# A change to a kernel

A Trainium2 kernel in raw Bass. Each change is traced through the code before it is run; then its result is given, and at the end why.

## The inputs

From the reference program:

~~~python
kernel_name = 'mk_adj_preln_d4_adj_r2_9d6167'
~~~

The reference program's inputs, by name, type and shape:

~~~text
x: float32 [4096, 128]
adj: float32 [4096, 4096]
L0_gnn_t: float32 [1]
L0_gnn_alpha: float32 [1]
L0_gnn_W: float32 [128, 128]
L0_gnn_b: float32 [128]
L1_gnn_ff0_w: float32 [2, 128, 128]
L1_gnn_ff1_w: float32 [2, 128, 128]
L1_gnn_attn_w: float32 [2, 256]
L1_gnn_g1: float32 [128]
L1_gnn_b1: float32 [128]
L1_gnn_g2: float32 [128]
L1_gnn_b2: float32 [128]
L2_gnn_cmt_weight: float32 [4096]
L2_gnn_W: float32 [128, 128]
L2_gnn_a: float32 [256]
~~~

## The kernel

This version passes the check below. Parts that the changes do not touch are left out, as marked.

~~~python
from contextlib import ExitStack
import concourse.bass as bass
from concourse import mybir
P = 128
ALU = mybir.AluOpType
ACT = mybir.ActivationFunctionType
F32 = mybir.dt.float32
U8 = mybir.dt.uint8
AX_X = mybir.AxisListType.X
EPS = 1e-5
class Steps:
    def __init__(self, eng, sem):
        self.eng, self.sem, self.done, self.extra = eng, sem, 0, None
    def mark(self, ins):
        ins.then_inc(self.sem, 1)
        self.done += 1
    def wait(self):
        self.eng.wait_ge(self.sem, self.done if self.extra is None else self.extra + self.done)
    def then(self, ins):
        self.mark(ins)
        self.wait()
    def enter(self, turn, per_turn):
        self.start, self.per_turn, self.extra = self.done, per_turn, turn * per_turn
    def leave(self, turns):
        assert self.done - self.start == self.per_turn, (self.done - self.start, self.per_turn)
        self.done, self.extra = self.start + self.per_turn * turns, None
def graph_layers(nc, x, adj, adj_t, diag, alpha, w0_t, bias0, ff0, ff0_t, ff1_t, attn, g1, b1, g2, b2,
                 w2, w2_t, a2, out, inputs1):
    N, D = x.shape
    T = N // P
    Q = 4
    S = T // Q
    QC = S * P
    DW = D + 1
    PW = D + 4
    HEADS = 2
    BANK = 512
    NB = (S + 2) // 3
    HALF = S // 2
    FIRST = 8
    RING, IDLE, SUMS, MASK = 0, 4, 5, 6
    HOMES = [0, 1, 2, 3, IDLE, MASK + 3, MASK + 4, MASK + 5, MASK + 6, MASK + 7, 0, 1, 2, 3, IDLE, SUMS, MASK + 6, MASK + 7,
             0, 1, 2, 3, IDLE, SUMS, 0, 1, 2, 3, IDLE, SUMS, 0, 1]
    DEEP = 32
    EDGE = (2, 3, 0, 1)
    EB = len(EDGE)
# ... lines 47 to 53 stand in the diff
            return ctx.enter_context(nc.sbuf_tensor(name, shape, dt))
        def sem(name):
            return ctx.enter_context(nc.semaphore(name))
        mask = sb("mask", [P, T * N], U8)
        X = sb("X", [P, T, D])
        G = sb("G", [P, 2, T, DW])
        ring = sb("ring", [P, 5, QC])
        U = sb("U", [P, S * DW])
        V = sb("V", [P, S, D])
        ident = sb("ident", [P, P])
# ... lines 64 to 69 stand in the diff
        score2 = sb("score2", [P, T, 2])
        norms = sb("norms", [P, 4, T])
        stats = sb("stats", [P, S, 6])
        mean = sb("mean", [P, S])
        parts = sb("parts", [P, 3, S])
        var = sb("var", [P, S])
        dev = sb("dev", [P, S])
        scale = sb("scale", [P, S])
        shift = sb("shift", [P, S])
        cols = sb("cols", [P, 32])
        rq = sb("rq", [P, S])
        inv = sb("inv", [P, S])
        zero = sb("zero", [P, S])
        centre = ring[:, 0, 0:P]
        E = [ring[:, i, :] for i in range(EB)]
        spare = ring[:, 4, :]
        w0T = spare[:, 0:D]
        turned_rows = spare[0:T, 0:P]
        added, added_t = ring[:, 0, :], ring[:, 1, :]
        part_turned = ring[:, 3, :]
        gather, col_part = ring[:, 2, 0:P], ring[:, 2, P:P + 32]
        folded = ring[:, 2, P + 32:P + 64]
        bias0_b = spare[:, D:2 * D]
        back_w = [spare[:, 2 * D + h * DW:2 * D + (h + 1) * DW] for h in range(HEADS)]
        o = 2 * D + HEADS * DW
        qcol = spare[:, o:o + 4]
        o += 4
        ff0raw = [spare[:, o + h * D:o + (1 + h) * D] for h in range(HEADS)]
        affine = ff0raw[1]
        w2raw = spare[:, o + 2 * D:o + 3 * D]
        dot_w = [w0T] + [spare[:, o + i * D:o + (i + 1) * D] for i in range(3)]
        proj2 = spare[:, o:o + D + 2]
        mean2 = spare[:, o + D + 2:o + 2 * D + 2]
        v_second = spare[:, o + 3 * D + 2 * S:o + 3 * D + 2 * S + T]
        fold, later = [spare[:, o + 3 * D + i * S:o + 3 * D + (i + 1) * S] for i in range(2)]
        stream3 = mask[:, 0:DEEP * QC * 4].bitcast(F32).rearrange("p (s c) -> p s c", c=QC)
        stream0 = mask[:, (Q - 1) * T * QC:].bitcast(F32).rearrange("p (s c) -> p s c", c=QC)
        U3 = U[:, :].rearrange("p (s d) -> p s d", d=DW)
# ... lines 108 to 114 stand in the diff
        sfall = hpart[0]
        seen = cols[:, 25:26]
        first_top, fall, vfix, wfix = [cols[:, i:i + 1] for i in range(26, 30)]
        warm = {ACT.Sqrt: cols[:, 30:31], ACT.Exp: cols[:, 31:32]}
        acc = ctx.enter_context(nc.psum_tensor("acc", [P, NB, BANK], F32))
        turn = ctx.enter_context(nc.psum_tensor("turn", [P, 2 * BANK], F32))
        mix = ctx.enter_context(nc.psum_tensor("mix", [P, NB, BANK], F32))
        mixed = mix[:, 0:2, :].rearrange("p b c -> p (b c)")
        mixed3 = mixed.rearrange("p (s d) -> p s d", d=D)
        one = mix[:, 2, 0:P]
        U2 = U[:, 0:QC].rearrange("p (c i) -> p c i", c=2)
        acc2 = acc[:, 0:2, :]
        SLOPE = {1: 0.01, 2: 0.01, 3: 0.2}
        rank = {1: score1[:, :, 0], 2: score1[:, :, 1], 3: score2[:, :, 0]}
        row = {1: score1[:, :, 2], 2: score1[:, :, 3], 3: score2[:, :, 1]}
        EARLY = T - S
        early_top = {1: 1, 3: 4}
        late_top = {1: 2, 2: 3, 3: 5}
        kept_rows = {1: 2, 3: 4}
        def idle(g, part):
            return G[:, g, part * S:(part + 1) * S, :].rearrange("p s d -> p (s d)")[:, 0:QC]
        rows_home = {(1, 0): idle(0, 0), (1, 1): idle(0, 3), (1, 2): idle(0, 2), (1, 3): idle(0, 3),
                     (2, 0): idle(1, 0), (2, 1): idle(1, 1), (2, 2): idle(1, 2), (2, 3): idle(1, 3),
# ... lines 138 to 143 stand in the diff
            return idle(1, q)
        x_first, centre_made = sem("x_first"), sem("centre_made")
        xt_kept, x_centred = sem("xt_kept"), sem("x_centred")
        x_loaded = [sem(f"x_loaded{q}") for q in range(Q)]
        w0_loaded, weights_loaded, w2_loaded = sem("w0_loaded"), sem("weights_loaded"), sem("w2_loaded")
        saved, back, stored = sem("saved"), sem("back"), sem("stored")
        last_made, last_summed = sem("last_made"), sem("last_summed")
        deep_loaded = [sem(f"deep_loaded{i}") for i in range(DEEP)]
        first_loaded = [sem(f"first_loaded{i}") for i in range(FIRST)]
        consts_made, dve_step = sem("consts_made"), sem("dve_step")
        own_kept, own_back = sem("own_kept"), sem("own_back")
# ... lines 155 to 161 stand in the diff
        dots_written, dots_loaded = sem("dots_written"), sem("dots_loaded")
        f_turned, f_wide, f_projected, f_placed = sem("f_turned"), sem("f_wide"), sem("f_projected"), sem("f_placed")
        top_placed, top_spread, bias_made, row_shifted = sem("top_placed"), sem("top_spread"), sem("bias_made"), sem("row_shifted")
        rq_shifted, fix_made = sem("rq_shifted"), sem("fix_made")
        v_made, w_made, r_made = sem("v_made"), sem("w_made"), sem("r_made")
        g_scaled = [sem(f"g_scaled{part}") for part in range(Q)]
        half_summed, mean_ready, mean_spread, mean_kept = sem("half_summed"), sem("mean_ready"), sem("mean_spread"), sem("mean_kept")
        fall_made, fold_made, fixed_v, fixed_w = sem("fall_made"), sem("fold_made"), sem("fixed_v"), sem("fixed_w")
        acc_paused = [sem(f"acc_paused{b}") for b in range(NB - 1)]
        acc_scaled = sem("acc_scaled")
        rows_turned, rows_ready, rows_written = sem("rows_turned"), sem("rows_ready"), sem("rows_written")
        rows_loaded = {at: sem(f"rows_loaded{at[0]}{at[1]}") for at in rows_home if at not in ((1, 0), (3, 0))}
        raw_written, raw_loaded, rows_kept = sem("raw_written"), sem("raw_loaded"), sem("rows_kept")
        mask_made, slot_used, e_made, e_used, deep_used = sem("mask_made"), sem("slot_used"), sem("e_made"), sem("e_used"), sem("deep_used")
        acc_summed = [sem(f"acc_summed{b}") for b in range(NB)]
        acc_taken = sem("acc_taken")
        own_made = sem("own_made")
        inv_ready, divided = sem("inv_ready"), sem("divided")
        post_done = sem("post_done")
        n_var, n_dev, n_scale, n_norm = sem("n_var"), sem("n_dev"), sem("n_scale"), sem("n_norm")
        n_turned, n_wide, ff_done, exp_made, half_made = sem("n_turned"), sem("n_wide"), sem("ff_done"), sem("exp_made"), sem("half_made")
        elu_made = sem("elu_made")
        small_turned, blocks_moved = sem("small_turned"), sem("blocks_moved")
        tile_added, col_summed, col_gathered, sums_turned = sem("tile_added"), sem("col_summed"), sem("col_gathered"), sem("sums_turned")
        block = ctx.enter_context(nc.Block())
        def fixed(v):
            return isinstance(v, int)
        def span(t, start, n):
            return t[:, start:start + n] if fixed(start) else t[:, bass.ds(start, n)]
        def edges(h, q):
            first = fixed(q) and q == 0
            if h == 1 and first:
                return [E[2], E[3], idle(0, SPARE), E[0], E[1]]
            if h == 3:
                return [E[0], E[1], idle(0, SPARE), E[2], E[3]] if first else [E[2], E[3], E[0], E[1]]
# ... lines 197 to 228 left out
        def tile0(q, k):
# ... lines 230 to 232 left out
            return ring[:, home, :] if home < IDLE else idle(1, Q - 1) if home == IDLE else U[:, 0:QC] if home == SUMS \
                else stream0[:, home - MASK, :]
        def last_in(home, before=T):
# ... lines 236 to 249 left out
        def quarters(eng, first, last, body, steps=None, per_turn=0):
            with eng.Fori(first, last + 1) as q:
                if steps:
                    steps.enter(q - first if first else q, per_turn)
                body(q)
            if steps:
                steps.leave(last + 1 - first)
# ... lines 257 to 260 left out
        def _(sp):
# ... lines 262 to 319 left out
            def write_raw(h):
                sp.wait_ge(f_placed, (Q if h == 1 else 2 * Q) + 1)
                sp.dma_start(raw_rows[fixes[h] - 1].rearrange("(s p) -> p s", p=P), row[h][:, 0:S],
                             allow_slow_non_contiguous=True).then_inc(raw_written, 16)
            def load_raw(h, home):
                sp.wait_ge(raw_written, 16 * fixes[h])
                sp.dma_start(home, raw_rows[fixes[h] - 1].partition_broadcast(P)).then_inc(raw_loaded, 16)
# ... lines 327 to 336 left out
            sp.wait_ge(f_placed, 2 * Q - 1)
            sp.dma_start(proj2[:, 0:D], w2).then_inc(w2_loaded, 16)
# ... lines 339 to 342 left out
            def load_rows(h, q):
                sp.dma_start(rows_home[h, q], given_rows[h - 1, q * QC:(q + 1) * QC].partition_broadcast(P))\
# ... lines 345 to 373 left out
            for q in range(1, Q):
                return_own(q - 1)
                if q == Q - 1:
                    sp.wait_ge(e_used, (2 * Q - 1) * (T - 1) + S)
                    load_raw(3, rows_home[3, 0])
                bring_back(q)
                if q == 1:
                    write_raw(3)
            return_own(Q - 1)
            sp.wait_ge(*all_summed(2, Q - 1))
            load_raw(3, late_home[3])
            write_rows(3)
            sp.wait_ge(*all_summed(2, Q - 1))
            load_rows(3, 1)
            sp.wait_ge(*all_summed(3, 0))
            load_rows(3, 2)
            sp.wait_ge(e_made, (2 * Q + 1) * T)
            load_rows(3, 3)
            layer3(0)
            quarters(sp, 1, Q - 1, layer3)
            for i, some in enumerate(LAST):
                sp.wait_ge(last_made, i + 1)
                sp.dma_start(out.rearrange("(t p) d -> p t d", p=P)[:, (Q - 1) * S:, :][:, some, :], V[:, some, :])\
                    .then_inc(stored, 16)
            sp.wait_ge(stored, 16 * (Q - 1 + len(LAST)))
        @block.gpsimd
        def _(pool):
            nc.gpsimd.memset(ident[:, :], 0.0).then_inc(consts_made, 1)
            pool.wait_ge(consts_made, 1)
# ... lines 403 to 417 stand in the diff
            pool.dma_start(w0T, dot_rows[0:P].partition_broadcast(P)).then_inc(dots_loaded, 16)
            pool.dma_start(spare[:, o:o + 3 * D], dot_rows[P:4 * P].partition_broadcast(P)).then_inc(dots_loaded, 16)
        @block.tensor
        def _(pe):
            def products(before, k, lhs, g, done, fix, some=range(S), narrow_after=False):
                for s in some:
                    b = s // 3
                    if fix and k == EARLY and s % 3 == 0:
                        pe.wait_ge(acc_scaled, 2 + b + 1)
                    if k == 0 and s % 3 == 0 and before is not None:
                        pe.wait_ge(acc_taken, before + (min(b, 1) if narrow_after else b) + 1)
                    mm = pe.matmul(acc[:, b, (s % 3) * DW:(s % 3) * DW + DW], lhs[:, s * P:(s + 1) * P], g,
                                   start=(k == 0 and s % 3 == 0), stop=(k == T - 1), skip_group_check=True)
                    if k == T - 1 and (s % 3 == 2 or s == S - 1):
                        mm.then_inc(acc_summed[b], 1)
                    elif s == S - 1:
                        mm.then_inc(done, 1)
                    elif fix and k == EARLY - 1 and s % 3 == 2:
                        mm.then_inc(acc_paused[b], 1)
            def wide_products(before, k, moving, g, used, fix):
                for c in range(2):
                    if fix and k == EARLY:
                        pe.wait_ge(acc_scaled, c + 1)
                    if k == 0:
                        pe.wait_ge(acc_taken, before + c + 1)
                    mm = pe.matmul(acc[:, c, :], g, moving[:, c * BANK:(c + 1) * BANK], start=(k == 0), stop=(k == T - 1),
                                   skip_group_check=True)
                    if k == T - 1:
                        mm.then_inc(acc_summed[c], 1)
                    elif c == 1:
                        mm.then_inc(used, 1)
                    elif fix and k == EARLY - 1:
                        mm.then_inc(acc_paused[0], 1)
            def spread(col, dst):
                return pe.transpose(dst, col.broadcast_to([P, P]), ident[:, :])
            def turn_v():
                for s in range(S):
                    mm = pe.transpose(turn[:, s * P:(s + 1) * P], V[:, s, :], ident[:, :])
                return mm
            def feed(h, p, weights, wide, spreads, posts):
                at = p if h == 0 else Q if h == 1 else p - 2 * Q + 1
                def turned():
                    pe.wait_ge(f_norm, p + 1)
                    wait(pe, rows_kept, spreads)
                    if h == 1:
                        for s in range(S):
                            mm = pe.transpose(turn[:, s * P:(s + 1) * P], G[:, 1, (p - Q) * S + s, 0:P], ident[:, :])
                    else:
                        mm = turn_v()
                    mm.then_inc(f_turned, 1)
                def project():
                    pe.wait_ge(f_wide, at + 1)
                    wait(pe, f_placed, p if h < 3 else p - Q)
                    wait(pe, post_done, posts)
                    for s in range(S):
                        dst = mix[:, 0, s * 4:s * 4 + 4] if h == 1 else mix[:, s // 3, (s % 3) * PW:(s % 3) * PW + wide]
                        turned_part = kept_turned(p - 3 * Q)[:, s * P:(s + 1) * P] if set_aside(h, p) else U[:, s * P:(s + 1) * P]
                        mm = pe.matmul(dst, turned_part, weights, start=True, stop=True, skip_group_check=True)
                    mm.then_inc(f_projected, 1)
                return turned, project
            def post1(h, q, spreads, feeds):
                j = q + h * Q
                def sums_back():
# ... lines 481 to 485 left out
                    for s in range(S):
                        mm = pe.matmul(mix[:, s // 3, (s % 3) * DW:(s % 3) * DW + DW], U[:, s * P:(s + 1) * P], back_w[h],
                                       start=True, stop=True, skip_group_check=True)
                    mm.then_inc(rows_back, 1)
# ... lines 490 to 493 left out
                def apply():
                    pe.wait_ge(n_wide, j + 1)
                    pe.wait_ge(f_placed, feeds)
                    for s in range(S):
                        mm = pe.matmul(mixed[:, s * P:(s + 1) * P], U[:, s * P:(s + 1) * P], ff1T[:, h, :],
                                       start=True, stop=True, skip_group_check=True)
                    mm.then_inc(ff_done, 1)
                return (sums_back, apply) if h == 0 or q < Q - 2 else (sums_back, turned, apply)
            def spread_top(i):
                pe.wait_ge(top_placed, i)
                spread(top, one).then_inc(top_spread, 1)
            def run(h, q, hooks):
                n = q + h * Q
                for k in range(T):
                    if h == 0:
                        pe.wait_ge(*loaded0(q, k))
                        if fixed(q) and q == 0 and k < S:
                            if k < HALF - 1:
                                pe.wait_ge(h_placed, k + 1)
                            elif k <= HALF:
                                pe.wait_ge(f_norm if k < HALF else f_placed, 1)
                        elif fixed(q) and q == 0 and k % S == 0:
                            pe.wait_ge(f_placed, k // S + 1)
                        lhs, used = tile0(q, k), slot_used
                    elif h == 4:
                        pe.wait_ge(*deep(q, k))
                        if fixed(q) and q == 0 and k % S == 0:
                            pe.wait_ge(f_norm, 4 * Q + k // S + 1)
                        lhs, used = stream3[:, k % DEEP, :], deep_used
                    else:
                        pe.wait_ge(e_made, (n - Q) * T + k + 1)
                        if fixed(q) and q == 0 and k % S == 0:
                            if h == 2:
                                pe.wait_ge(f_norm, 2 * Q + k // S + 1)
                            else:
                                pe.wait_ge(g_scaled[k // S], fixes[h])
                        lhs, used = edges(h, q)[k % len(edges(h, q))], e_used
                        if k == 0 and h != 2 and not (fixed(q) and q == 0):
                            pe.wait_ge(fixed_v, fixes[h])
                    fix = fixes[h] if h in fixes and fixed(q) and q == 0 else 0
                    before = None if fixed(n) and n == 0 else taken(h, q - 1) if not (fixed(q) and q == 0) else taken(h - 1, Q - 1)
                    if h in (1, 2, 4):
                        wide_products(before, k, lhs, G[:, h % 2, k, 0:P], used, fix)
                    else:
                        products(before, k, lhs, G[:, h % 2, k, :], used, fix, narrow_after=fixed(n) and n == 3 * Q)
                    if k in hooks:
                        hooks[k]()
            nothing = nc.const_aps.tensor(0.0, (P, P), F32)
            for i in range(WARM):
                pe.matmul(one, nothing, nothing, start=True, stop=True, skip_group_check=True)
            pe.wait_ge(consts_made, 2)
            for half in range(2):
                pe.wait_ge(x_loaded[0] if half else x_first, 16)
                for s in range(half * HALF, (half + 1) * HALF):
                    mm = pe.transpose(turn[:, s * P:(s + 1) * P], X[:, s, :], ident[:, :])
                mm.then_inc(f_turned if half else h_turned, 1)
            pe.wait_ge(centre_made, 1)
            for half in range(2):
                pe.wait_ge(xt_kept, half + 1)
                pe.matmul(turn[:, half * BANK:(half + 1) * BANK], centre, U[:, half * BANK:(half + 1) * BANK],
                          start=True, stop=True, skip_group_check=True).then_inc(x_centred, 1)
            pe.wait_ge(w0_loaded, 16)
            own = [feed(0, p, w0T, D, 0, 0) for p in range(Q)]
            for half in range(2):
                pe.wait_ge(f_wide if half else h_wide, 1)
# ... lines 559 to 574 stand in the diff
                    .then_inc(back_summed, 1)
            run(0, 1, {3: turn_weights_back})
            for q in range(2, Q - 1):
                run(0, q, {})
            run(0, Q - 1, {23: lambda: spread_top(early_top[1])})
            def turn_rows(h):
                pe.wait_ge(r_made, h)
                pe.transpose(mix[0:T, 2, 0:P], row[h], ident[:, :]).then_inc(rows_turned, 1)
            def stage1(q, more={}):
                m = kept_rows[1]
                if fixed(q) and q == 0:
                    own = feed(1, 2 * Q - 1, qcol, 4, 1, Q)
                    ks = [17, 18, 19, 23, 25]
                    run(1, q, at(ks, own + (lambda: spread_top(late_top[1]),
                                            lambda: turn_rows(1), lambda: (pe.wait_ge(rows_ready, 1), spread_top(late_top[2])))))
                else:
                    ks = [1, 23]
                    run(1, q, beside(at(ks, post1(0, q - 1, m, 2 * Q)), more))
            stage1(0)
            stage1(1, {26: lambda: turn_rows(2)})
            pe.wait_ge(rows_ready, 2)
            quarters(pe, 2, Q - 1, stage1)
            def stage2(q):
                m = kept_rows[1]
                if fixed(q) and q == 0:
                    ks = [0, 21]
                    run(2, q, at(ks, post1(0, Q - 1, m, 2 * Q)))
                    return
                steps = post1(1, q - 1, m, 2 * Q + max(0, q - 2))
                waiting = feed(3, q - 2 + 3 * Q, proj2, D + 2, m, q + 2 * Q)[1:] if q > 1 else ()
                if last_of(q):
                    own = feed(3, q - 1 + 3 * Q, proj2, D + 2, m, q + 2 * Q)
                    ks = [1, 11, 12, 19, 25, 26, 28]
                    run(2, q, at(ks, steps + waiting + own + (lambda: spread_top(early_top[3]),)))
                else:
                    ks = [0, 15, 20][:2 + len(waiting)]
                    run(2, q, at(ks, steps + waiting))
            stage2(0)
            pe.wait_ge(qv2_placed, 1)
            for q in range(1, Q):
                stage2(q)
            def spread_mean():
                pe.wait_ge(mean_ready, 1)
                pe.wait_ge(f_placed, 3 * Q)
# ... lines 619 to 622 left out
            run(3, 0, at(ks, steps + (lambda: spread_top(late_top[3]), spread_mean,
                                      lambda: turn_rows(3))))
            def stage3(q):
                run(3, q, {})
            quarters(pe, 1, Q - 2, stage3)
            run(3, Q - 1, {})
            def post3(q):
                def sums_back():
                    pe.wait_ge(acc_taken, taken(4, q + 1))
                    for s in range(S - 1):
                        mm = pe.transpose(turn[:, s * P:(s + 1) * P], U[:, s * P:(s + 1) * P], ident[:, :])
                    mm.then_inc(sums_turned, 1)
                def columns():
                    pe.wait_ge(col_summed, q + 1)
                    pe.matmul(mix[:, 2, 0:32], gather, col_part, start=True, stop=True, skip_group_check=True).then_inc(col_gathered, 1)
                return [sums_back, columns] if q == Q - 1 else [columns]
            run(4, 0, {})
            for q in range(1, Q - 1):
                run(4, q, at([9 if q == 1 else 3], post3(q - 1)))
            hooks = at([3], post3(Q - 2))
            for k in range(T):
                pe.wait_ge(*deep(Q - 1, k))
                for c in range(2):
# ... lines 646 to 648 left out
                    mm = pe.matmul(acc[:, c, 0:n], G[:, 0, k, 0:P], stream3[:, k, c * BANK:c * BANK + n], start=(k == 0), stop=(k == T - 1),
                                   skip_group_check=True)
                    if k == T - 1:
                        mm.then_inc(acc_summed[c], 1)
# ... lines 653 to 655 left out
            for k in range(T):
                mm = pe.matmul(acc[:, 2, 0:D], stream3[:, k, (S - 1) * P:S * P], G[:, 0, k, 0:D], start=(k == 0), stop=(k == T - 1),
                               skip_group_check=True)
                if k in hooks:
                    hooks[k]()
            mm.then_inc(last_summed, 1)
        @block.scalar
        def _(act):
# ... lines 664 to 679 left out
            def widen(got, n, done, scale_=None, bias_=None, halves=None):
                act.wait_ge(got, n)
                for c in range(2):
                    src, dst = turn[:, c * BANK:(c + 1) * BANK], U[:, c * BANK:(c + 1) * BANK]
                    if halves is not None:
                        ins = act.activation(dst, src, ACT.Identity, accum_out=hpart[c])
# ... lines 686 to 716 left out
            def feed(h, p, q, between=()):
# ... lines 718 to 762 left out
                if h == 1:
                    act.copy(blocks(score1, q), mix[:, 0, 0:4 * S].rearrange("p (s c) -> p s c", c=4)).then_inc(f_placed, 1)
# ... lines 765 to 770 left out
            def place(h, q):
# ... lines 772 to 777 left out
                ins.then_inc(f_placed, 1)
# ... lines 779 to 852 left out
            def post1(h, q, beside=(), fed=False):
# ... lines 854 to 882 left out
                if h == 0:
                    act.wait_ge(elu_made, q + 1)
                    act.activation(V[:, :, :], V[:, :, :], ACT.Copy, bias=-1.0, scale=1.0 / HEADS).then_inc(half_made, 1)
# ... lines 886 to 894 left out
            def post0(q):
                act.wait_ge(f_placed, q + Q)
# ... lines 897 to 906 left out
            act.wait_ge(weights_loaded, 16 * WEIGHTS)
# ... lines 908 to 959 left out
        def _(dve):
# ... lines 961 to 967 left out
            def statistics(src, made):
# ... lines 969 to 971 left out
                def rest():
# ... lines 973 to 978 left out
                    dve.tensor_scalar(mean[:, :], twice, 0.5, None, ALU.mult)
                    dve.tensor_tensor(apart, apart, apart, ALU.mult)
                    st.then(dve.tensor_scalar(squares, squares, 1.0 / D, EPS, ALU.mult, ALU.add))
                    dve.scalar_tensor_tensor(var[:, :], apart, 0.25, squares, ALU.mult, ALU.add).then_inc(made, 1)
                return [half, rest]
            def scales(got, n, done, keep=None):
                dve.wait_ge(got, n)
                st.then(dve.reciprocal(scale[:, :], dev[:, :]))
                if keep is not None:
                    i, q = keep
                    st.mark(dve.tensor_copy(blocks(norms[:, i, :], q), scale[:, :]))
                ins = dve.scalar_tensor_tensor(shift[:, :], mean[:, :], -1.0, scale[:, :], ALU.mult, ALU.mult)
# ... lines 991 to 994 left out
            def feed(h, p, q):
# ... lines 996 to 999 left out
                def input_ready():
                    if fixed(p) and p == 2 * Q - 1:
                        dve.wait_ge(*all_summed(0, Q - 1))
                        st.mark(dve.memset(G[:, 1, q * S:T, D - 1], 1.0))
                    dve.wait_ge(f2_in, q + 1)
                def dots(c):
# ... lines 1006 to 1009 left out
                    for s in range(S):
                        ins = dve.scalar_tensor_tensor(V[:, s, :], blocks(G[:, 1, :, :], q, 1, s)[:, 0, 0:D], 1.0, dot_w[c],
                                                       ALU.mult, ALU.mult, accum_out=blocks(score1, q, 1, s)[:, 0, c:c + 1])
                    if c == 3:
                        ins.then_inc(f_placed, 1)
                    else:
                        st.mark(ins)
# ... lines 1017 to 1040 left out
            def early_of(h):
                def first():
                    dve.wait_ge(f_placed, (2 * Q if h == 1 else 3 * Q) - 1)
                    dve.reduce_max(top, rank[h][:, 0:EARLY], AX_X).then_inc(top_placed, 1)
                def second():
# ... lines 1046 to 1048 left out
                    st.then(dve.reduce_max(first_top, one, AX_X))
# ... lines 1050 to 1052 left out
                return [first, second]
            def biases(h, largest):
                dve.tensor_scalar(vbias, largest, -SLOPE[h], None, ALU.mult)
                dve.tensor_scalar(wbias, largest, -(1.0 - SLOPE[h]), None, ALU.mult).then_inc(bias_made, 1)
            def top_of(h):
                late = h in fixes
                def first():
                    dve.wait_ge(f_placed, 2 * Q if h < 3 else 3 * Q)
                    dve.reduce_max(top, rank[h][:, EARLY if late else 0:T], AX_X).then_inc(top_placed, 1)
                def second():
# ... lines 1063 to 1067 left out
                    st.then(dve.reduce_max(bigc, one, AX_X))
# ... lines 1069 to 1071 left out
                    if h == 3:
# ... lines 1073 to 1076 left out
                        dve.scalar_tensor_tensor(fold, fold, SLOPE[h], fold, ALU.mult, ALU.max)
                        st.then(dve.scalar_tensor_tensor(later, later, SLOPE[h], later, ALU.mult, ALU.max))
# ... lines 1079 to 1082 left out
                    if h == 1:
                        st.then(dve.tensor_tensor(fall, first_top, bigc, ALU.subtract))
                        dve.tensor_scalar(sfall, fall, SLOPE[h], None, ALU.mult)
# ... lines 1086 to 1090 left out
                return [first, second]
            def scale_sums(h):
                if h == 1:
                    dve.wait_ge(fold_kept, 1)
                    for c in range(2):
# ... lines 1096 to 1099 left out
                        dve.tensor_tensor(acc[:, c, :], acc[:, c, :], U2[:, c, :], ALU.mult).then_inc(acc_scaled, 1)
                    return
                dve.wait_ge(fold_made, 1)
                for b in range(NB):
# ... lines 1104 to 1110 left out
                    dve.tensor_tensor(sums, sums, f, ALU.mult).then_inc(acc_scaled, 1)
            def scale_g(h, part):
# ... lines 1113 to 1118 left out
                dve.tensor_tensor(gp[:, :, 0:D], gp[:, :, 0:D], v, ALU.mult).then_inc(g_scaled[part], 1)
            def run(h, q, hooks):
                m = q + (h - 1) * Q
                early = fixed(q) and q == 0 and h in fixes
                slots = edges(h, q)
                L = len(slots)
                if h == 3:
                    dve.wait_ge(own_back, 16 * (q + 1))
                if early:
                    dve.wait_ge(rows_kept, kept_rows[h] - 1)
                else:
                    dve.wait_ge(rows_loaded[h, q], 16)
                if early:
                    dve.wait_ge(w_made, early_top[h])
                elif fixed(q) and q == 0:
                    dve.wait_ge(w_made, late_top[h])
                elif h in fixes:
                    dve.wait_ge(fixed_w, fixes[h])
                for k in range(T):
                    if early and k == EARLY:
                        dve.wait_ge(rows_kept, kept_rows[h])
                        dve.wait_ge(w_made, late_top[h])
                    if k >= L:
                        dve.wait_ge(e_used, m * (T - 1) + k - L + 1)
                    elif early and k == SPARE:
                        if h == 1:
                            dve.wait_ge(*read0(Q - 1, (SPARE + 1) * S - 1))
                        else:
                            dve.wait_ge(e_used, (m - 1) * (T - 1) + (SPARE + 1) * S)
                    elif fixed(q) and m == 0:
                        if k == 0:
                            dve.wait_ge(mask_made, Q * T)
                        dve.wait_ge(*read0(Q - 1, last_in(EDGE[k - (k > SPARE)])))
                    else:
                        i = k - (early and k > SPARE)
                        if i < EB - 1:
                            dve.wait_ge(e_used, m * (T - 1) - 2 + i)
                        else:
                            dve.wait_ge(*(all_summed(h - 1, Q - 1) if fixed(q) and q == 0 else all_summed(h, q - 1)))
                    dve.scalar_tensor_tensor(slots[k % L], late_home[h] if early and k >= EARLY else rows_home[h, q], rank[h][:, k:k + 1], span(mask, (q * T + k) * QC, QC),
                                             ALU.max, ALU.mult).then_inc(e_made, 1)
                    if k in hooks:
                        hooks[k]()
# ... lines 1162 to 1165 left out
            dve.memset(G[:, 1, :, D - 1], 1.0)
            st.mark(dve.memset(hmean, 0.0))
            own = [feed(0, p, p) for p in range(Q)]
            dve.wait_ge(consts_made, 2)
            dve.tensor_scalar(centre, ident[:, :], 1.0 / D, None, ALU.subtract).then_inc(centre_made, 1)
            dve.wait_ge(x_first, 16)
            own[0][0]()
            dve.wait_ge(x_loaded[0], 16)
            own[0][1]()
            own[0][2]()
            dve.wait_ge(f_scale, 1)
            dve.wait_ge(f_projected, 1)
            dve.tensor_tensor(G[:, 0, HALF:S, 0:D], mixed3[:, HALF:, :], scale[:, HALF:].unsqueeze(2).broadcast_to([P, HALF, D]),
                              ALU.mult).then_inc(f_placed, 1)
            def own_feed(q):
                return [lambda: (dve.wait_ge(x_loaded[q], 16), own[q][0]())] + own[q][1:]
            def masks(q, hooks):
                if fixed(q) and q == Q - 1:
                    dve.wait_ge(acc_summed[NB - 1], Q - 1)
                    dve.wait_ge(mask_made, (Q - 1) * T)
                for k in range(T):
                    if last_of(q) and k % (T // FIRST) == 0 and last_in(MASK + k // (T // FIRST)) is not None:
                        dve.wait_ge(*read0(q, last_in(MASK + k // (T // FIRST))))
                    dve.wait_ge(*loaded0(q, k))
                    dve.tensor_scalar(span(mask, (q * T + k) * QC, QC), tile0(q, k), 0.0, None,
                                      ALU.is_gt).then_inc(mask_made, 1)
                    if k in hooks:
                        hooks[k]()
            def prepare():
# ... lines 1195 to 1202 stand in the diff
                dve.wait_ge(back_summed, 1)
                for h in range(HEADS):
                    dve.tensor_copy(back_w[h][:, 0:D], mix[:, h, 0:D])
                    dve.tensor_copy(back_w[h][:, D:DW], ident[:, D - 1:D])
                for c, i in enumerate((1, 3, 0, 2)):
                    ins = dve.tensor_copy(qcol[:, c:c + 1], mix[:, 2, i:i + 1])
                ins.then_inc(back_placed, 1)
            def dots_there():
                dve.wait_ge(dots_loaded, 32)
            def small_turn(p):
                dve.wait_ge(f_norm, p + 1)
                dve.wait_ge(f_wide, p)
                dve.transpose(turn[:, :], flat_v).then_inc(f_turned, 1)
            masks(0, at([0, 1, 2, 6, 7, 8, 11, 16, 17, 18, 21], own_feed(1) + own_feed(2) + [lambda: small_turn(2)]
                        + own_feed(3) + [lambda: small_turn(3)]))
            prepare()
            dve.wait_ge(consts_made, 2)
            def post0(q):
                def divisors():
                    dve.wait_ge(acc_taken, taken(0, q + 1))
                    st.then(dve.tensor_scalar(inv[:, :], Ud, alphac, restc, ALU.mult, ALU.add))
                    st.then(dve.tensor_scalar(zero[:, :], inv[:, :], 0.0, None, ALU.is_equal))
                    st.then(dve.tensor_tensor(inv[:, :], inv[:, :], zero[:, :], ALU.add))
                    st.mark(dve.reciprocal(inv[:, :], inv[:, :]))
                    st.then(dve.tensor_scalar(zero[:, :], zero[:, :], -1.0, 1.0, ALU.mult, ALU.add))
                    st.mark(dve.tensor_tensor(inv[:, :], inv[:, :], zero[:, :], ALU.mult))
                def own_part():
                    st.wait()
                    dve.wait_ge(own_made, q + 1)
                    dve.scalar_tensor_tensor(Uf, Uf, alphac, V3, ALU.mult, ALU.add).then_inc(inv_ready, 1)
# ... lines 1233 to 1239 left out
                def self_loops():
                    dve.wait_ge(own_kept, 16 * (q + 1))
                    for s in range(S):
                        ins = dve.tensor_tensor(diagonal(q, s), diagonal(q, s), ident[:, :], ALU.max)
                    st.mark(ins)
# ... lines 1245 to 1253 left out
            def post1(h, q):
                j = q + h * Q
                n = j + Q
                def residual():
# ... lines 1258 to 1260 left out
                    st.mark(dve.reciprocal(inv[:, 6:8], mix[:, 2, 0:2 * DW].rearrange("p (s d) -> p s d", d=DW)[:, :, D]))
# ... lines 1262 to 1267 left out
                def some(first):
                    for s in range(first, first + HALF):
                        ins = dve.scalar_tensor_tensor(U3[:, s, 0:D], mix[:, s // 3, (s % 3) * DW:(s % 3) * DW + D], inv[:, s:s + 1],
                                                       V[:, s, :], ALU.mult, ALU.add)
# ... lines 1272 to 1280 left out
                def elu():
                    dve.wait_ge(exp_made, j + 1)
                    ins = dve.scalar_tensor_tensor(V3, V3, 1.0, mixed3, ALU.min, ALU.add)
                    if h == 0:
                        ins.then_inc(elu_made, 1)
                    else:
                        st.mark(ins)
                def add():
                    if h == 0:
                        dve.wait_ge(half_made, q + 1)
                        ins = dve.tensor_tensor(blocks(X, q), blocks(X, q), V3, ALU.add)
                    else:
                        st.wait()
                        ins = dve.scalar_tensor_tensor(blocks(X, q), V3, 1.0 / HEADS, blocks(X, q), ALU.mult, ALU.add)
# ... lines 1295 to 1305 left out
            def late_steps(h):
                first, second = top_of(h)
                return [lambda: (first(), second())] + ([] if h == 1 else [lambda: scale_g(h, Q - 1)]) + [lambda: scale_sums(h)]
            other, last = top_of(2), post0(Q - 1)
            ks = [4, 4, 6, 8, 8, 11, 11, 14, 15, 16, 22, 24, 26, 27, 30]
            run(1, 0, at(ks, last[:-1] + feed(1, 2 * Q - 1, Q - 1) + late_steps(1) + other + last[-1:]))
            def scale_norms():
                dve.wait_ge(v_made, late_top[2])
                for i in (2, 3):
                    ins = dve.tensor_tensor(norms[:, i, :], norms[:, i, :], v_second, ALU.mult)
# ... lines 1316 to 1320 left out
            def stage1(q, more={}):
                ks = [5, 6, 7, 11, 11, 17, 29, 30]
                run(1, q, beside(at(ks, post1(0, q - 1)), more))
# ... lines 1324 to 1327 left out
            run(2, 0, at(ks, post1(0, Q - 1)))
            dve.wait_ge(w2_loaded, 16)
            dve.tensor_copy(proj2[:, D:D + 1], qv[:, 5:6])
            dve.tensor_copy(proj2[:, D + 1:D + 2], qv[:, 4:5]).then_inc(qv2_placed, 1)
            def stage2(q):
                steps = post1(1, q - 1) + feed(3, q - 1 + 3 * Q, q - 1)
                waiting = {13: feed(3, q - 2 + 3 * Q, q - 2)[-1]} if q > 1 else {}
                if last_of(q):
                    ks = [4, 4, 6, 8, 9, 16, 16, 18, 20, 23, 28, 30, 30]
                    run(2, q, beside(at(ks, steps + early_of(3)), waiting))
                else:
                    ks = [4, 5, 6, 7, 8, 11, 19, 19, 20, 22, 23, 26]
                    run(2, q, beside(at(ks, steps[:-1]), waiting))
# ... lines 1341 to 1343 left out
            def mean_of_all():
                dve.wait_ge(half_summed, Q)
                dve.tensor_scalar(hmean, hmean, 1.0 / N, None, ALU.mult).then_inc(mean_ready, 1)
# ... lines 1347 to 1351 left out
            run(3, 0, at(ks, last + feed(3, 4 * Q - 1, Q - 1) + late_steps(3) + [mean_of_all, keep_mean]))
# ... lines 1353 to 1366 left out
            def stage3(q):
                ks = [2, 6, 9, 11, 14, 16]
                run(3, q, at(ks, post2(q - 1) + feed(4, q - 1 + 4 * Q, q - 1)))
# ... lines 1370 to 1384 left out
            def gather_made():
                st.then(dve.reduce_sum(folded, ident[:, :].rearrange("p (g c) -> p c g", c=32), AX_X))
                st.mark(dve.tensor_copy(gather.rearrange("p (g c) -> p g c", c=32), folded.unsqueeze(1).broadcast_to([P, 4, 32])))
            def post3(q):
# ... lines 1389 to 1391 left out
                def divisors():
# ... lines 1393 to 1400 left out
                    st.then(dve.tensor_scalar(zero[:, :], zero[:, :], -1.0, 1.0, ALU.mult, ALU.add))
                    st.mark(dve.tensor_tensor(inv[:, :], inv[:, :], zero[:, :], ALU.mult))
                def results(some):
                    for s in range(S)[some]:
                        sums = flat[:, s * P:(s + 1) * P] if q < Q - 1 else acc[:, 2, 0:D] if s == S - 1 else turn[:, s * P:(s + 1) * P]
                        ins = dve.scalar_tensor_tensor(V[:, s, :], sums, inv[:, s:s + 1], blocks(X, q, 1, s)[:, 0, :],
                                                       ALU.mult, ALU.add)
                    return ins
                def first_half():
# ... lines 1410 to 1413 left out
                    st.mark(results(slice(0, HALF)))
                def second_half():
                    results(slice(HALF, S)).then_inc(post_done, 1)
                def in_parts():
# ... lines 1418 to 1420 left out
                    for i, some in enumerate(LAST):
# ... lines 1422 to 1431 left out
def kernel(**inputs):
# ... lines 1433 to 1437 left out
    given = {
# ... lines 1439 to 1441 left out
        "ff0": g["L1_gnn_ff0_w"], "ff0_t": g["L1_gnn_ff0_w"].transpose(0, 2, 1),
        "ff1_t": g["L1_gnn_ff1_w"].transpose(0, 2, 1), "attn": g["L1_gnn_attn_w"].reshape(4, P).T,
        "g1": g["L1_gnn_g1"], "b1": g["L1_gnn_b1"], "g2": g["L1_gnn_g2"], "b2": g["L1_gnn_b2"],
        "w2": g["L2_gnn_W"], "w2_t": g["L2_gnn_W"].T, "a2": g["L2_gnn_a"].reshape(2, P).T,
    }
    arrays, args = {}, []
    for name, a in given.items():
        a = np.ascontiguousarray(a)
        arrays[f"in_{name}"] = a
        args.append(nc.dram_tensor(f"in_{name}", a.shape, mybir.dt.from_np(a.dtype), kind="ExternalInput").ap())
    args.append(nc.dram_tensor("out_x", g["x"].shape, F32, kind="ExternalOutput").ap())
    args.append(nc.dram_tensor("inputs1", (P, g["x"].size // P), F32, kind="Internal").ap())
# ... lines 1454 to 1456 left out
~~~

## The check

Each version is built for the chip and then run in the instruction-level simulator with its race detector on. The run must end, and the outputs must be finite and agree with the reference within bounds. A version can fail by a data race, a semaphore race, a deadlock, NaN or inf, wrong values, a read of memory that it has not written, or a refusal by the build. The simulator fills memory that was never written with NaN and refuses most reads of bytes that still belong to an earlier tile.

## Change 1, to the kernel above

~~~diff
--- before.py
+++ after.py
@@ -47,7 +47,7 @@
     SPARE = 2
     BLOCKED = (2, 3)
     ASIDE = 2
-    WEIGHTS = 14
+    WEIGHTS = 10
     WARM = 6
     with ExitStack() as ctx:
         def sb(name, shape, dt=F32):
@@ -64,6 +64,7 @@
         given_blocks = nc.dram_tensor("given_blocks", (P, T * P), U8, kind="Internal").ap()
         given_rows = nc.dram_tensor("given_rows", (3, N), F32, kind="Internal").ap()
         dot_rows = nc.dram_tensor("dot_rows", (4 * P,), F32, kind="Internal").ap()
+        attn_rows = nc.dram_tensor("attn_rows", (6 * P,), F32, kind="Internal").ap()
         raw_rows = nc.dram_tensor("raw_rows", (2, QC), F32, kind="Internal").ap()
         ff1T = sb("ff1T", [P, HEADS, D])
         score1 = sb("score1", [P, T, 4])
@@ -108,7 +109,6 @@
         flat = U[:, 0:S * D]
         g1c, b1c, g2c, b2c, alphac, restc, top, bigc, wbias, vbias = [cols[:, i:i + 1] for i in range(10)]
         twice, apart, squares = [parts[:, i, :] for i in range(3)]
-        attnc = cols[:, 10:16]
         qv = cols[:, 16:22]
         hpart = [cols[:, 22 + c:23 + c] for c in range(2)]
         hmean = cols[:, 24:25]
@@ -138,6 +138,7 @@
                      (3, 0): idle(0, 0), (3, 1): idle(0, 1), (3, 2): idle(0, 2), (3, 3): idle(0, 3)}
         late_home = {1: idle(0, 1), 3: idle(0, 3)}
         fixes = {1: 1, 3: 2}
+        attn_b, attn_product = ring[:, 1, 0:6 * P], ring[:, 2, 0:6 * D]
         def set_aside(h, p):
             return h == 3 and p < 3 * Q + ASIDE
         def kept_turned(q):
@@ -155,7 +156,7 @@
         affine_made, back_summed, back_placed = sem("affine_made"), sem("back_summed"), sem("back_placed")
         norms_scaled, rows_back = sem("norms_scaled"), sem("rows_back")
         fold_kept = sem("fold_kept")
-        qv_summed, qv2_placed = sem("qv_summed"), sem("qv2_placed")
+        attn_kept, attn_spread, qv2_placed = sem("attn_kept"), sem("attn_spread"), sem("qv2_placed")
         f_var, f_dev, f_scale, f_norm = sem("f_var"), sem("f_dev"), sem("f_scale"), sem("f_norm")
         f2_var, f2_dev, f2_scale, f2_in = sem("f2_var"), sem("f2_dev"), sem("f2_scale"), sem("f2_in")
         h_turned, h_wide, h_projected, h_placed = sem("h_turned"), sem("h_wide"), sem("h_projected"), sem("h_placed")
@@ -403,15 +404,20 @@
             nc.gpsimd.affine_select(out=ident[:, :], in_=ident[:, :], compare_op=ALU.not_equal, fill=1.0,
                                     base=0, pattern=[[-1, P]], channel_multiplier=1).then_inc(consts_made, 1)
             loads = [(bias0_b, bias0.partition_broadcast(P)), (alphac, alpha.partition_broadcast(P)),
-                     (w2raw, w2_t), (attnc[:, 0:4], attn), (attnc[:, 4:6], a2),
+                     (w2raw, w2),
                      (back_w[0][:, 0:D], ff0_t[0]), (back_w[1][:, 0:D], ff0_t[1])]
-            loads += [(ff0raw[h], ff0[h]) for h in range(HEADS)]
             loads += [(c, v.rearrange("(c o) -> c o", o=1)) for c, v in ((g1c, g1), (b1c, b1), (g2c, g2), (b2c, b2))]
             loads += [(ff1T[:, :, :], ff1_t.rearrange("h c o -> c h o"))]
             assert len(loads) == WEIGHTS
             pool.wait_ge(x_loaded[1], 16)
             for dst, src in loads:
                 pool.dma_start(dst, src).then_inc(weights_loaded, 16)
+            for first, cols_of in ((0, attn), (4, a2)):
+                n = cols_of.shape[1]
+                pool.dma_start(attn_rows[first * P:(first + n) * P].rearrange("(c p) -> p c", p=P), cols_of,
+                               allow_slow_non_contiguous=True).then_inc(attn_kept, 16)
+            pool.wait_ge(attn_kept, 32)
+            pool.dma_start(attn_b, attn_rows.partition_broadcast(P)).then_inc(attn_spread, 16)
             pool.wait_ge(back_placed, 1)
             pool.dma_start(dot_rows.rearrange("(c p) -> p c", p=P), qcol, allow_slow_non_contiguous=True).then_inc(dots_written, 16)
             pool.wait_ge(dots_written, 16)
@@ -559,16 +565,10 @@
                 for s in range(half * HALF, (half + 1) * HALF):
                     mm = pe.matmul(mixed[:, s * P:(s + 1) * P], V[:, s, :], w0T, start=True, stop=True, skip_group_check=True)
                 mm.then_inc(f_projected if half else h_projected, 1)
-            def scores_behind_projections():
-                pe.wait_ge(weights_loaded, 16 * WEIGHTS)
-                pe.wait_ge(f_placed, Q)
-                for h, raw in enumerate(ff0raw + [w2raw]):
-                    mm = pe.matmul(one[:, 2 * h:2 * h + 2], raw, attnc[:, 2 * h:2 * h + 2], start=True, stop=True,
-                                   skip_group_check=True)
-                mm.then_inc(qv_summed, 1)
-            run(0, 0, {5: own[1][0], 6: own[1][1], 14: own[2][1], 21: own[3][1], 28: scores_behind_projections})
+            run(0, 0, {5: own[1][0], 6: own[1][1], 14: own[2][1], 21: own[3][1]})
             def turn_weights_back():
                 pe.wait_ge(affine_made, 1)
+                pe.wait_ge(f_placed, Q)
                 for h in range(HEADS):
                     pe.matmul(mix[:, h, 0:D], affine, back_w[h][:, 0:D], start=True, stop=True, skip_group_check=True)
                 pe.matmul(mix[:, 2, 0:4], affine, qv[:, 0:4], start=True, stop=True, skip_group_check=True)\
@@ -1195,8 +1195,12 @@
                 dve.wait_ge(weights_loaded, 16 * WEIGHTS)
                 dve.wait_ge(consts_made, 2)
                 st.mark(dve.tensor_scalar(restc, alphac, -1.0, 1.0, ALU.mult, ALU.add))
-                dve.wait_ge(qv_summed, 1)
-                st.mark(dve.tensor_copy(qv, one[:, 0:6]))
+                dve.wait_ge(attn_spread, 16)
+                for i in range(6):
+                    own_weights = back_w[i // 2][:, 0:D] if i < 4 else w2raw
+                    ins = dve.scalar_tensor_tensor(attn_product[:, i * D:(i + 1) * D], own_weights, 1.0, attn_b[:, i * P:(i + 1) * P],
+                                                   ALU.mult, ALU.mult, accum_out=qv[:, i:i + 1])
+                st.mark(ins)
                 st.then(dve.tensor_scalar(affine, ident[:, :], ident[:, D - 1:D], g1c, ALU.subtract, ALU.mult))
                 dve.tensor_copy(affine[:, D - 1:D], b1c).then_inc(affine_made, 1)
             def place_back():
~~~

### Trace

1. Hunks, in order.
 - `WEIGHTS` goes from 14 to 10.
 - A DRAM tensor `attn_rows` of 6*P floats is added.
 - `attnc` (cols 10:16) is removed.
 - `attn_b = ring[:, 1, 0:6 * P]` and `attn_product = ring[:, 2, 0:6 * D]` are added.
 - `qv_summed` is replaced by `attn_kept` and `attn_spread`.
 - Pool: `w2raw` is loaded from `w2` rather than `w2_t`. The attnc and ff0raw loads go. Two DRAM-to-DRAM writes and one broadcast load are added.
 - PE: the hook at k=28 of `run(0, 0)` goes, and `pe.wait_ge(f_placed, Q)` moves into `turn_weights_back`.
 - DVE `prepare`: six multiply-and-accumulate instructions write `qv` in place of a PSUM copy.

2. Sizes. `HOMES` has 18 + 14 = 32 entries, so T = 32, N = 4096, S = 8, QC = 1024. With D = 128, `attn_b` takes 768 of the 1024 columns of ring slot 1, and `attn_product` takes 768 of slot 2. No SBUF is added.

3. Load count. bias0_b, alphac, w2raw, back_w[0] and back_w[1] make 5; g1, b1, g2, b2 make 9; ff1T makes 10. `assert len(loads) == WEIGHTS` holds. All waits use `16 * WEIGHTS` = 160, as do ACT's and DVE's, and only these loads increment `weights_loaded`.

4. Attention rows. `attn` is [P,4] and `a2` is [P,2] (both `.T` and made contiguous). For first=0, n=4 the write covers attn_rows[0:512]; for first=4, n=2 it covers [512:768]. The element at c*P+p gets attn[p,c]. The two ranges are disjoint and together complete. `pool.wait_ge(attn_kept, 32)` needs both full increments, so nothing partial meets it. The broadcast then reads all 768 written values. The Trainium skill's DMA page says a DMA reading what an earlier one wrote needs a wait on the full completion count; that wait stands here. `attn_spread` reaches 16 with one DMA and is waited for at 16.

5. Arithmetic. The old matmul gave out[m,c] = sum over k of raw[k,m]*attnc[k,c]. With raw = ff0[h], that is the sum of ff0[h][k,m]*attn[k,c]. The new operand is back_w[h][:,0:D] = ff0_t[h], whose [m,k] is ff0[h][k,m]; it is multiplied by attn_b block i, which holds attn[k,i] along k, and summed over k. This is the same sum. For i = 0,1 h = 0, for i = 2,3 h = 1, matching the old columns 2h:2h+2. For i = 4,5 the old raw was w2_t, [k,m] = W[m,k]; the new w2raw = w2 has [m,k] = W[m,k]. Same again. Does accum_out give the sum? `dots` uses the identical form, 1.0 then ALU.mult, ALU.mult with accum_out, for row scores, so the operation is the same sum of products. The difference is fp32 rounding only.

6. Operands. All are SBUF fp32, partitions 0 to 127, two tensor inputs both starting in quadrant 0. No quadrant mismatch arises. The outputs overlap neither input.

7. Are `back_w` and `w2raw` still intact at the read? `weights_loaded` at 160 precedes. back_w is overwritten in the step that follows `dve.wait_ge(back_summed, 1)`, later on DVE. w2raw (o+2D:o+3D) is overwritten by the pool's dots DMA, which waits on `back_placed` and `dots_written`, hence after `back_placed`, which DVE issues after prepare. `affine` is ff0raw[1], at o+D:o+2D. It was formerly loaded by DMA and then overwritten by DVE. Now DVE alone writes it: columns 0:D by tensor_scalar, then column D-1 by tensor_copy. It is fully written before `affine_made`.

8. DVE ordering of `qv`. Six instructions run, the last marked; then `st.then(...)` on affine waits for every mark, including this one, before the tensor_copy that increments `affine_made`. PE reads `qv[:, 0:4]` after `pe.wait_ge(affine_made, 1)`. The Trainium skill says the VectorE queue is strict FIFO, so the first five precede the marked one. The later `qv[:, 4:6]` reads on DVE follow many waits. The product slices are disjoint and never read.

9. PE side. Was `f_placed >= Q` needed before mix is overwritten? The h = 0 projections land in mix, and their last reader increments f_placed. The removed hook held that wait; now `turn_weights_back` does it before writing mix[:, 0], [:, 1] and [:, 2]. The mix bank 2 columns `one[:, 0:6]` lose both writer and reader together. The sole use of `qv_summed` among printed lines went with them. No removed wait leaves a bank unguarded.

10. Deadlock? DVE in `prepare` waits for `attn_spread`. Pool reaches it after `x_loaded[1]` and its own DMAs only, which do not depend on DVE's prepare. PE at k=3 of run(0,1) waits for `affine_made`, which DVE produces after masks(0), whose feeds need own[2] projected in run(0,0) at k=14. PE has passed that. `f_placed` reaches Q from those feeds. No cycle.

11. Ring slots 1 and 2: who else touches them, and when? The aliases `added_t` (slot 1) and `gather`, `col_part`, `folded` (slot 2) belong to the final layer by their users. `E[1]`, `E[2]` are filled by DVE in run(1, 0), later on the same engine with waits between. `centre` is slot 0, a different slot. The tile homes remain: HOMES[1] = 1 and HOMES[2] = 2 are adjacency tiles. The lines of `tile0` that select the home and SP's load loop are left out. The printed evidence says HOMES belongs to the last quarter: `last_in` guards in `masks` apply only for `last_of(q)`, `run` in layer 1 waits for `read0(Q - 1, last_in(...))`, and `first_loaded` has FIRST = 8 entries, matching stream0, which is 32*1024 bytes = 8 slots of 4 KiB.

12. If quarters 0 to 2 go through the 8 stream0 slots, a load into ring slot 1 for (3,1) follows in SP's order the loads of quarter 2. Reusing a stream0 slot for quarter 2 requires that DVE's mask of an earlier tile be finished, since DVE reads each tile too. Any mask of quarter 1 or 2 is issued by DVE after `prepare()`, which comes after masks(0, ...) and contains the `attn_spread` wait and all reads of attn_b with st waits. Such a mask_made count therefore orders both the pool's DMA into slot 1 and the DVE writes in slot 2 before the SP load. The exposure would be an early prefetch of ring tiles before that point; no printed line shows one.

13. Semaphores: net one more. DRAM grows by 3 KiB.

14. Weighing. Loads, sums, semaphores, PSUM guarding and removed waits all close. The riskiest new access is the pool DMA into `ring[:, 1, 0:6 * P]` with DVE's writes to `ring[:, 2, ...]` against SP's last-quarter tile loads. It closes through `dve.wait_ge(attn_spread, 16)` ahead of every quarter 1 and 2 `mask_made`, subject to the omitted SP loop. The forecast is a pass, with a data race as the remaining alternative.

Verdict before the run: it passes the check (chance of passing: 83 in 100).

### Result

The version passed the check.

## Why change 1 passed

A near version failed with a data race:

~~~text
RaceCondition: Single-core race (core 0)
WRITE(ring) without proper synchronization with prior op WRITE(ring) which is DVE instruction #110, but this WRITE is only synchronized with DVE instructions through #100.
Prior Instruction I-6325 : DVE TensorScalarPtr wait:S[attn_spread]>=16 out=[dt.float32@ring_set+2048:[[5120, 128], [1, 128]], dt.float32@cols_set+16:[[32, 128], [1, 1]]] in=[dt.float32@ring_set+4352:[[5120, 128], [1, 128]], 1, dt.float32@ring_set+1024:[[5120, 128], [1, 128]]] op0=AluOpType.mult reverse0=False op1=AluOpType.mult reverse1=False apply_transpose=False is_tensor_scalar_addr=False is_scalar_tensor_tensor=True is_tensor_tensor_scan=False negate_second_output=False 
[cut]
~~~

From that version to this one:

~~~diff
--- before.py
+++ after.py
@@ -139,5 +139,5 @@
         late_home = {1: idle(0, 1), 3: idle(0, 3)}
         fixes = {1: 1, 3: 2}
-        attn_b, attn_product = ring[:, 1, 0:6 * P], ring[:, 2, 0:D]
+        attn_b, attn_product = ring[:, 1, 0:6 * P], ring[:, 2, 0:6 * D]
         def set_aside(h, p):
             return h == 3 and p < 3 * Q + ASIDE
@@ -1199,5 +1199,5 @@
                 for i in range(6):
                     own_weights = back_w[i // 2][:, 0:D] if i < 4 else w2raw
-                    ins = dve.scalar_tensor_tensor(attn_product, own_weights, 1.0, attn_b[:, i * P:(i + 1) * P],
+                    ins = dve.scalar_tensor_tensor(attn_product[:, i * D:(i + 1) * D], own_weights, 1.0, attn_b[:, i * P:(i + 1) * P],
                                                    ALU.mult, ALU.mult, accum_out=qv[:, i:i + 1])
                 st.mark(ins)
~~~

The easiest place to break is the product output that nobody reads. Each of the six `scalar_tensor_tensor` instructions in `prepare` is used for its `accum_out=qv[:, i:i + 1]`, yet each also writes a full D-wide product. Nothing waits between them; only the last is marked, by `st.mark(ins)`.

The passing version gives each its own slice: `ring[:, 2, 0:6 * D]`, written as `attn_product[:, i * D:(i + 1) * D]`. The slices and the six `qv` columns are disjoint, so no pair needs an order. The near version had `ring[:, 2, 0:D]` for all six.

Its message shows the prior write I-6325, DVE #110, with output `ring_set+2048`, the start of slot 2. The accumulator is at `cols_set+16`, so this is i = 0. The inputs are at 4352, which is `back_w[0]` (4096 + 256), and at 1024, which is `attn_b`. The later write is cut from the message; likely it is i = 1. It was "only synchronized with DVE instructions through #100".

The deciding rule comes from the message: two DVE writes to the same bytes need proper synchronization between them, and program order does not count. The other data paths hold by `pool.wait_ge(attn_kept, 32)`, `dve.wait_ge(attn_spread, 16)` and the later `st.then` before `affine_made`.

The trace in hindsight. The forecast was right. Step 8 decided it, with "The product slices are disjoint and never read"; it did not state that a shared slice would race. Step 14 ranked ring slots 1 and 2 against SP's tile loads as riskiest, whereas the near run broke on the products themselves.



Steps 11 and 12 rested on the omitted tile and SP load lines, and step 10 partly on omitted feed code. The pass settles, for the simulator only, the doubts about early ring tile loads, deadlock and the rounding of the new sums. Behaviour on a chip is not run.

To carry over. When a matmul is replaced by several VectorE instructions kept only for `accum_out`, check that their unread main outputs go to disjoint bytes or have a wait or an explicit drain between them, since the race detector counts those writes too.
